# A change to a kernel

A Trainium2 kernel in raw Bass. Each change is traced through the code before it is run; then its result is given, and at the end why.

## The inputs

From the reference program:

~~~python
kernel_name = 'mk_adj_preln_d1_adj_256_335a5b'
_drawn_inputs = setup_inputs
def setup_inputs(seed: int = 0):
    np.random.seed(seed)
    _w = jnp.asarray
    def _rec_inputs():
        import jax
        import jax.numpy as jnp
        _gk = jax.random.key(seed)
        x = -0.000929 + 1 * jax.random.normal(jax.random.fold_in(_gk, 1), (8192, 256), jnp.float32)
        _a = jax.random.bernoulli(jax.random.fold_in(_gk, 2), 0.00390625, (8192, 8192))
        _a = jnp.logical_or(_a, jnp.eye(8192, dtype=bool))
        _af = _a.astype(jnp.float32)
        _af = _af * jax.random.uniform(jax.random.fold_in(_gk, 3), (8192, 8192), jnp.float32, 0.05, 1)
        adj = _af
        return x, adj
    x, adj = _rec_inputs()
    def _L0_gnn_setup():
        import jax, jax.numpy as jnp
        import numpy as np
        N = 4096
        IN = 256
        H = 8
        D = 32
        ALPHA = 0.2
        key = jax.random.key(seed)
        ks = jax.random.split(key, 9)
        xav = lambda k, sh: jax.random.normal(k, sh, jnp.float32) * np.float32(np.sqrt(2.0 / (sh[0] + sh[-1])))
        return {'x': jax.random.normal(ks[0], (N, IN), jnp.float32), 'adj_matrix': jax.random.uniform(ks[1], (N, N), jnp.float32), 'W': xav(ks[2], (H * D, IN)), 'We': xav(ks[3], (H, 1)), 'be': jnp.zeros((H,), jnp.float32), 'a_src': xav(ks[4], (H, D)), 'a_dst': xav(ks[5], (H, D)), 'Wr': xav(ks[6], (H * D, IN)), 'br': jnp.zeros((H * D,), jnp.float32)}
    _L0_gnn_all = _L0_gnn_setup()
    _L0_gnn_in = {k: v for k, v in _L0_gnn_all.items() if k in ('W', 'We', 'be', 'a_src', 'a_dst', 'Wr', 'br', )}
    del _L0_gnn_all
    return {
        "x": x,
        "adj": adj,
        "L0_gnn_W": _L0_gnn_in["W"],
        "L0_gnn_We": _L0_gnn_in["We"],
        "L0_gnn_be": _L0_gnn_in["be"],
        "L0_gnn_a_src": _L0_gnn_in["a_src"],
        "L0_gnn_a_dst": _L0_gnn_in["a_dst"],
        "L0_gnn_Wr": _L0_gnn_in["Wr"],
        "L0_gnn_br": _L0_gnn_in["br"],
    }
def setup_inputs(seed=0):
    import zlib
    import numpy as np
    out = dict(_drawn_inputs(seed))
    spreads = {'L0_gnn_be': (0.0, 0.8), 'L0_gnn_br': (0.0, 0.1)}
    factors = {'L0_gnn_We': 3.947, 'L0_gnn_a_src': 2.776}
    for name, (base, spread) in spreads.items():
        noise = np.random.default_rng([zlib.crc32(name.encode()), seed]).standard_normal(out[name].shape)
        drawn = base * np.exp(spread * noise) if base else spread * noise
        out[name] = jnp.asarray(drawn.astype(out[name].dtype))
    for name, factor in factors.items():
        out[name] = (out[name] * factor).astype(out[name].dtype)
    return out
~~~

## The kernel

This version passes the check below.

~~~python
import concourse.bass as bass
from concourse import mybir
from contextlib import ExitStack
F32 = mybir.dt.float32
BF16 = mybir.dt.bfloat16
U32 = mybir.dt.uint32
I32 = mybir.dt.int32
ALU = mybir.AluOpType
ACT = mybir.ActivationFunctionType
AX = mybir.AxisListType
P = 128
ALPHA = 0.2
EPS = 1e-5
SEG = 256
SLOTS = 64
GS = 8
NG = SLOTS // GS
FIRM = 5
CODE = 8192
PAD = -3.0e38
FLOOR = -5.0e37
CHUNK = 64
MAIN, SLOW = 0, 1
def build(nc, x, adj, W, We, be, a_src, a_dst, Wr, br, out):
    N, IN = x.shape
    H, D = a_src.shape
    E = D + 1
    C = H * E
    RS = IN + H
    T = N // P
    NSEG = N // SEG
    KC = IN // P
    HC = H // KC
    XQ = 4
    CNT = 2048
    NCNT = N // CNT
    NCH = N // CHUNK
    h_rows = nc.dram_tensor("h_rows", (N, C), F32, kind="Internal").ap()
    r_rows = nc.dram_tensor("r_rows", (N, IN), F32, kind="Internal").ap()
    ctx = ExitStack()
    with ctx:
        def sb(name, shape, dt=F32):
            return ctx.enter_context(nc.sbuf_tensor(name, shape, dt))
        def ps(name, shape):
            return ctx.enter_context(nc.psum_tensor(name, shape, F32))
        def sem(name):
            return ctx.enter_context(nc.semaphore(name))
        ident = sb("ident", [P, P])
        ones = sb("ones", [1, P])
        w_nat = sb("w_nat", [P, KC, IN])
        wr_nat = sb("wr_nat", [P, KC, IN])
        w_t = sb("w_t", [P, KC, C])
        wr_t = sb("wr_t", [P, KC, RS])
        a_col = sb("a_col", [P, 2, KC])
        a_diag = sb("a_diag", [P, KC, 2 * H])
        bias_row = sb("bias_row", [1, RS])
        we_row = sb("we_row", [P, H])
        stats = sb("stats", [P, T, 6])
        mom = sb("mom", [P, 3, T])
        rstd = sb("rstd", [P, T])
        nmr = sb("nmr", [P, T])
        hn = sb("hn", [P, 2, IN])
        h_t = sb("h_t", [P, 2, IN])
        h_row = sb("h_row", [P, 2, C])
        r_row = sb("r_row", [P, 2, IN])
        s_src = sb("s_src", [P, T, H])
        gath = sb("gath", [P, SLOTS * C])
        adj_t = sb("adj_t", [P, 2, N])
        seg_i = sb("seg_i", [P, NSEG, 8], I32)
        seg_base = sb("seg_base", [P, NSEG * 8])
        row_i = sb("row_i", [P, 1], I32)
        row_id = sb("row_id", [P, 1])
        top_v = sb("top_v", [P, NSEG * 8])
        top_j = sb("top_j", [P, NSEG * 8], U32)
        col = sb("col", [P, NSEG * 8])
        vpos = sb("vpos", [P, NSEG * 8])
        code = sb("code", [P, NSEG * 8], U32)
        key_hi = sb("key_hi", [P, NSEG * 8], U32)
        key_lo = sb("key_lo", [P, NSEG * 8], U32)
        list_hi = sb("list_hi", [P, SLOTS], U32)
        list_lo = sb("list_lo", [P, SLOTS], U32)
        nb = sb("nb", [P, SLOTS], U32)
        own = sb("own", [P, SLOTS])
        pen = sb("pen", [P, SLOTS])
        vhi = sb("vhi", [P, SLOTS], U32)
        vlist = sb("vlist", [P, SLOTS], U32)
        idx = sb("idx", [P, 2, SLOTS], U32)
        score0 = sb("score0", [P, 2, SLOTS * H])
        sgn = sb("sgn", [P, 2, CNT], BF16)
        npos = sb("npos", [P, 2, NCNT])
        kept = sb("kept", [P, 2])
        junk = sb("junk", [P, NSEG * 8])
        worst = sb("worst", [1, 2])
        cut = sb("cut", [1, 4])
        cum = sb("cum", [1, 4])
        plan = sb("plan", [1, 2, 4], U32)
        flags = sb("flags", [1, T])
        ords = sb("ords", [1, T + 1])
        todo = sb("todo", [1, T, 2], U32)
        z = sb("z", [P, 2, GS * H + H])
        corr = sb("corr", [P, 4, H])
        gmax = sb("gmax", [P, H])
        m = sb("m", [P, 2, H])
        acc = sb("acc", [P, C])
        rden = sb("rden", [P, H])
        r_in = sb("r_in", [P, 2, IN])
        o_buf = sb("o_buf", [P, 2, IN])
        v_in = sb("v_in", [P, CHUNK])
        p_tr = [ps(f"p_tr{i}", [P, IN]) for i in range(2)]
        p_a = [ps(f"p_a{i}", [P, C]) for i in range(2)]
        p_b = [ps(f"p_b{i}", [P, RS]) for i in range(2)]
        p_st = ps("p_st", [P, 2 * P])
        x_sb = gath[:, 0:T * IN].rearrange("p (t c) -> p t c", c=IN)
        slots = gath[:, :].rearrange("p (s c) -> p s c", c=C)
        cells = gath[:, :].rearrange("p (a e) -> p a e", e=E)
        w_in = sem("w_in")
        x_in = [sem(f"x_in{q}") for q in range(XQ)]
        consts = sem("consts")
        diag_ok = sem("diag_ok")
        wtr_ok = sem("wtr_ok")
        wtr_used = sem("wtr_used")
        var_ok = sem("var_ok")
        std_ok = sem("std_ok")
        norm_ok = sem("norm_ok")
        hn_ok = sem("hn_ok")
        tr_ok = sem("tr_ok")
        ht_ok = sem("ht_ok")
        mm_ok = sem("mm_ok")
        hrow_ok = sem("hrow_ok")
        rrow_ok = sem("rrow_ok")
        h_st = [sem(f"h_st{i}") for i in range(2)]
        r_st = [sem(f"r_st{i}") for i in range(2)]
        base_ok = sem("base_ok")
        adj_in = [sem(f"adj_in{i}") for i in range(2)]
        segs_done = sem("segs_done")
        count_ok = sem("count_ok")
        kept_ok = sem("kept_ok")
        worst_tr = sem("worst_tr")
        plan_self = sem("plan_self")
        list_ok = sem("list_ok")
        rows_in = [sem(f"rows_in{g}") for g in range(NG)]
        z_ok = sem("z_ok")
        p_ok = sem("p_ok")
        w_ok = sem("w_ok")
        sum_ok = sem("sum_ok")
        merged = sem("merged")
        r_ld = [sem(f"r_ld{i}") for i in range(2)]
        o_ok = sem("o_ok")
        o_st = [sem(f"o_st{i}") for i in range(2)]
        todo_ok = sem("todo_ok")
        sl_h = sem("sl_h")
        sl_v = sem("sl_v")
        sl_r = sem("sl_r")
        sl_z = sem("sl_z")
        sl_p = sem("sl_p")
        sl_w = sem("sl_w")
        sl_sum = sem("sl_sum")
        sl_free = sem("sl_free")
        sl_o = sem("sl_o")
        sl_st = sem("sl_st")
        passed = {k: sem(f"passed_{k}") for k in ("sp", "pool", "act", "dve", "pe")}
        def wait_reg(eng, name, sm, value):
            eng.wait_ge(sm, value)
            eng.sem_inc(passed[name], 1)
        block = ctx.enter_context(nc.Block())
        @block.sync
        def _(sp):
            for n, (dst, src) in enumerate(((w_nat, W), (wr_nat, Wr))):
                sp.dma_start(dst[:, :, :], src.rearrange("(c p) i -> p c i", p=P)).then_inc(w_in, 16)
            with nc.allow_non_contiguous_dma(reason="small vectors"):
                for n, a in enumerate((a_src, a_dst)):
                    for c in range(KC):
                        sp.dma_start(a_col[:, n, c:c + 1],
                                     a[c * HC:(c + 1) * HC, :].rearrange("h (d o) -> (h d) o", o=1)).then_inc(w_in, 16)
                sp.dma_start(we_row[:, :], We.rearrange("h o -> o h").partition_broadcast(P)).then_inc(w_in, 16)
            sp.dma_start(bias_row[0:1, IN:RS], be.rearrange("(o h) -> o h", o=1)).then_inc(w_in, 16)
            sp.dma_start(bias_row[0:1, 0:IN], br.rearrange("(o h) -> o h", o=1)).then_inc(w_in, 16)
            xt = x.rearrange("(t p) c -> p t c", p=P)
            for q in range(XQ):
                a, b = q * T // XQ, (q + 1) * T // XQ
                sp.dma_start(x_sb[:, a:b, :], xt[:, a:b, :]).then_inc(x_in[q], 16)
            for t in range(2):
                sp.dma_start(adj_t[:, t, :], adj[t * P:(t + 1) * P, :]).then_inc(adj_in[t], 16)
            with sp.Fori(0, T // 2) as i:
                for b in range(2):
                    wait_reg(sp, "sp", hrow_ok, 2 * i + b + 3)
                    sp.dma_start(h_rows[bass.ds((2 * i + b) * P, P), :], h_row[:, b, :]).then_inc(h_st[b], 16)
                    wait_reg(sp, "sp", rrow_ok, 2 * i + b + 3)
                    sp.dma_start(r_rows[bass.ds((2 * i + b) * P, P), :], r_row[:, b, :]).then_inc(r_st[b], 16)
            for b in range(2):
                sp.wait_ge(r_st[b], 16 * (T // 2) + 16)
            def load_r(t, b, n):
                wait_reg(sp, "sp", o_ok, t + 1)
                sp.dma_start(r_in[:, b, :], r_rows[bass.ds(t * P, P), :]).then_inc(r_ld[b], 16)
            def load_adj(t, b):
                wait_reg(sp, "sp", segs_done, t + 1)
                wait_reg(sp, "sp", count_ok, t + 1)
                sp.dma_start(adj_t[:, b, :], adj[bass.ds((t + 2) * P, P), :]).then_inc(adj_in[b], 16)
            def store_o(t, b):
                wait_reg(sp, "sp", o_ok, t + 3)
                sp.dma_start(out[bass.ds(t * P, P), :], o_buf[:, b, :]).then_inc(o_st[b], 16)
            load_r(0, 0, 0)
            load_adj(0, 0)
            with sp.Fori(0, T // 2 - 2) as i:
                for b in range(2):
                    t = 2 * i + 1 + b
                    load_r(t, 1 - b, 0)
                    load_adj(t, 1 - b)
                    store_o(t - 1, b)
            for t in range(T - 3, T):
                load_r(t, t % 2, 0)
                if t + 2 < T:
                    load_adj(t, t % 2)
                store_o(t - 1, (t - 1) % 2)
            store_o(T - 1, (T - 1) % 2)
            for b in range(2):
                sp.wait_ge(o_st[b], 16 * (T // 2) + 16)
            sp.wait_ge(todo_ok, 1)
            with sp.Fori(0, T) as t:
                flag = sp.value_load(todo[0:1, t, 0:1], min_val=0, max_val=1)
                nth = sp.value_load(todo[0:1, t, 1:2], min_val=0, max_val=T)
                with sp.If(flag > 0):
                    wait_reg(sp, "sp", sl_free, nth * NCH + 1)
                    sp.dma_start(r_in[:, 0, :], r_rows[bass.ds(t * P, P), :]).then_inc(sl_r, 16)
                    with sp.Fori(0, NCH) as i:
                        wait_reg(sp, "sp", sl_free, nth * NCH + i + 1)
                        sp.dma_start(slots[:, 0:CHUNK, :],
                                     h_rows[bass.ds(i * CHUNK, CHUNK), :].partition_broadcast(P)).then_inc(sl_h, 16)
                        sp.dma_start(v_in[:, :], adj[bass.ds(t * P, P), bass.ds(i * CHUNK, CHUNK)]).then_inc(sl_v, 16)
                    wait_reg(sp, "sp", sl_o, nth + 1)
                    sp.dma_start(out[bass.ds(t * P, P), :], o_buf[:, 0, :]).then_inc(sl_st, 16)
                    wait_reg(sp, "sp", sl_st, 16 * nth + 32)
        @block.gpsimd
        def _(pool):
            nc.gpsimd.memset(ident[:, :], 0.0).then_inc(base_ok, 1)
            nc.gpsimd.memset(gath[:, T * IN:SLOTS * C], 0.0).then_inc(consts, 1)
            nc.gpsimd.memset(ones[:, :], 1.0).then_inc(consts, 1)
            pool.wait_ge(base_ok, 1)
            nc.gpsimd.affine_select(out=ident[:, :], in_=ident[:, :], compare_op=ALU.not_equal, fill=1.0,
                                    base=0, pattern=[[-1, P]], channel_multiplier=1).then_inc(consts, 1)
            nc.gpsimd.iota(seg_i[:, :, :], [[SEG, NSEG], [0, 8]], base=CODE, channel_multiplier=0).then_inc(base_ok, 1)
            nc.gpsimd.iota(row_i[:, :], [[0, 1]], base=0, channel_multiplier=1).then_inc(base_ok, 1)
            for b in range(2):
                pool.wait_ge(h_st[b], 16 * (T // 2) + 16)
                pool.wait_ge(r_st[b], 16 * (T // 2) + 16)
            def gather(b, s):
                pool.indirect_dma_start(slots[:, s, :], None, h_rows[:, :],
                                        bass.IndirectOffsetOnAxis(ap=idx[:, b, s:s + 1], axis=0)
                                        ).then_inc(rows_in[s // GS], 16)
            def gather_tile(t, b):
                wait_reg(pool, "pool", list_ok, t + 1)
                longest = pool.value_load(plan[0:1, b, 0:1], min_val=0, max_val=SLOTS)
                for s in range(SLOTS):
                    if s < FIRM * GS:
                        if s % GS == 0:
                            wait_reg(pool, "pool", sum_ok, NG * t + s // GS + 1)
                        gather(b, s)
                    else:
                        with pool.If(longest > s):
                            if s % GS == 0:
                                wait_reg(pool, "pool", sum_ok, NG * t + s // GS + 1)
                            gather(b, s)
            with pool.Fori(0, T // 2) as i:
                for b in range(2):
                    gather_tile(2 * i + b, b)
        @block.scalar
        def _(act):
            act.wait_ge(var_ok, 1)
            nc.scalar.activation(rstd[:, :], mom[:, 1, :], ACT.Sqrt).then_inc(std_ok, 1)
            act.wait_ge(norm_ok, 1)
            def norm(t, b):
                wait_reg(act, "act", tr_ok, t + 1)
                nc.scalar.activation(hn[:, b, :], x_sb[:, t, :], ACT.Relu, scale=rstd[:, bass.ds(t, 1)],
                                     bias=nmr[:, bass.ds(t, 1)]).then_inc(hn_ok, 1)
            norm(0, 0)
            def evacuate(t, b, i):
                wait_reg(act, "act", mm_ok, t + 3)
                wait_reg(act, "act", h_st[b], 16 * i + 16)
                nc.scalar.activation(h_row[:, b, :], p_a[b][:, 0:C], ACT.Copy).then_inc(hrow_ok, 1)
            with act.Fori(0, T // 2 - 1) as i:
                for b in range(2):
                    norm(2 * i + b + 1, 1 - b)
                    evacuate(2 * i + b, b, i)
            norm(T - 1, 1)
            evacuate(T - 2, 0, T // 2 - 1)
            evacuate(T - 1, 1, T // 2 - 1)
            def count(t, b, loads):
                wait_reg(act, "act", adj_in[b], loads)
                wait_reg(act, "act", kept_ok, t + 1)
                for q in range(NCNT):
                    if q >= 2:
                        act.drain()
                    nc.scalar.activation(sgn[:, q % 2, :], adj_t[:, b, q * CNT:(q + 1) * CNT], ACT.Relu)
                    act.drain()
                    last = nc.scalar.activation(sgn[:, q % 2, :], sgn[:, q % 2, :], ACT.Sign,
                                                accum_out=npos[:, b, q:q + 1])
                last.then_inc(count_ok, 1)
            def exps(t):
                for g in range(NG):
                    wait_reg(act, "act", z_ok, NG * t + g + 1)
                    nc.scalar.activation(cells[:, g * GS * H:(g + 1) * GS * H, D], z[:, g % 2, 0:GS * H], ACT.Exp)
                    nc.scalar.activation(corr[:, g % 4, :], z[:, g % 2, GS * H:], ACT.Exp).then_inc(p_ok, 1)
            count(0, 0, 16)
            with act.Fori(0, T // 2 - 1) as i:
                count(2 * i + 1, 1, 16 * i + 16)
                exps(2 * i)
                count(2 * i + 2, 0, 16 * i + 32)
                exps(2 * i + 1)
            count(T - 1, 1, 16 * (T // 2))
            exps(T - 2)
            exps(T - 1)
            act.wait_ge(todo_ok, 1)
            with act.Fori(0, T) as t:
                flag = act.value_load(todo[0:1, t, 0:1], min_val=0, max_val=1)
                nth = act.value_load(todo[0:1, t, 1:2], min_val=0, max_val=T)
                with act.If(flag > 0):
                    with act.Fori(0, NCH) as i:
                        wait_reg(act, "act", sl_z, nth * NCH + i + 1)
                        nc.scalar.activation(cells[:, 0:CHUNK * H, D], score0[:, 0, :], ACT.Exp)
                        nc.scalar.activation(corr[:, 0, :], z[:, 0, GS * H:], ACT.Exp).then_inc(sl_p, 1)
        @block.tensor
        def _(pe):
            pe.wait_ge(consts, 3)
            pe.wait_ge(w_in, 16 * (5 + 2 * KC))
            n = 0
            for nat in (w_nat, wr_nat):
                for c in range(KC):
                    for k in range(KC):
                        if n >= 2:
                            pe.wait_ge(wtr_used, n - 1)
                        nc.tensor.transpose(p_tr[n % 2][:, 0:P], nat[:, c, k * P:(k + 1) * P],
                                            ident[:, :]).then_inc(wtr_ok, 1)
                        n += 1
            pe.wait_ge(diag_ok, 1)
            for k in range(KC):
                for c in range(KC):
                    last = nc.tensor.matmul(p_b[k][:, 0:2 * H], w_nat[:, c, k * P:(k + 1) * P], a_diag[:, c, :],
                                            start=(c == 0), stop=(c == KC - 1))
                last.then_inc(wtr_ok, 1)
            pe.wait_ge(wtr_used, n + KC)
            def tr(t, b):
                wait_reg(pe, "pe", hn_ok, t + 1)
                wait_reg(pe, "pe", ht_ok, t + 1)
                for k in range(KC):
                    last = nc.tensor.transpose(p_tr[b][:, k * P:(k + 1) * P], hn[:, b, k * P:(k + 1) * P], ident[:, :])
                last.then_inc(tr_ok, 1)
            tr(0, 0)
            def project(t, b):
                wait_reg(pe, "pe", ht_ok, t + 3)
                wait_reg(pe, "pe", hrow_ok, t + 1)
                wait_reg(pe, "pe", rrow_ok, t + 1)
                for k in range(KC):
                    nc.tensor.matmul(p_a[b][:, :], h_t[:, b, k * P:(k + 1) * P], w_t[:, k, :],
                                     start=(k == 0), stop=(k == KC - 1))
                for k in range(KC):
                    nc.tensor.matmul(p_b[b][:, :], h_t[:, b, k * P:(k + 1) * P], wr_t[:, k, :],
                                     start=(k == 0), stop=False)
                last = nc.tensor.matmul(p_b[b][:, :], ones[0:1, :], bias_row[0:1, :], start=False, stop=True)
                last.then_inc(mm_ok, 1)
            with pe.Fori(0, T // 2 - 1) as i:
                for b in range(2):
                    tr(2 * i + b + 1, 1 - b)
                    project(2 * i + b, b)
            tr(T - 1, 1)
            project(T - 2, 0)
            project(T - 1, 1)
            def turn(t):
                wait_reg(pe, "pe", kept_ok, t + 3)
                nc.tensor.transpose(p_st[0:1, 0:P], kept[:, 0:1], ident[:, :])
                nc.tensor.transpose(p_st[0:1, P:2 * P], kept[:, 1:2], ident[:, :]).then_inc(worst_tr, 1)
            def sums(t):
                for g in range(NG):
                    wait_reg(pe, "pe", merged, NG * t + g + 1)
                    wait_reg(pe, "pe", p_ok, NG * t + g + 2)
                    wait_reg(pe, "pe", w_ok, NG * t + g + 1)
                    for s in range(GS):
                        last = nc.tensor.matmul(p_a[g % 2][:, 0:C], ident[:, :], slots[:, g * GS + s, :],
                                                start=(s == 0), stop=(s == GS - 1))
                    last.then_inc(sum_ok, 1)
            turn(0)
            with pe.Fori(0, T - 1) as t:
                turn(t + 1)
                sums(t)
            sums(T - 1)
            pe.wait_ge(todo_ok, 1)
            with pe.Fori(0, T) as t:
                flag = pe.value_load(todo[0:1, t, 0:1], min_val=0, max_val=1)
                nth = pe.value_load(todo[0:1, t, 1:2], min_val=0, max_val=T)
                with pe.If(flag > 0):
                    with pe.Fori(0, NCH) as i:
                        wait_reg(pe, "pe", sl_p, nth * NCH + i + 1)
                        wait_reg(pe, "pe", sl_w, nth * NCH + i + 1)
                        for s in range(CHUNK):
                            last = nc.tensor.matmul(p_a[0][:, 0:C], ident[:, :], slots[:, s, :],
                                                    start=(s == 0), stop=(s == CHUNK - 1))
                        last.then_inc(sl_sum, 1)
        @block.vector
        def _(v):
            V = nc.vector
            def bc(ap, shape, axis):
                return ap.unsqueeze(axis).broadcast_to(shape)
            for sm, n in ((tr_ok, 2), (ht_ok, 2), (mm_ok, 2), (hrow_ok, 2), (rrow_ok, 2), (kept_ok, 2),
                          (merged, 2), (o_ok, 2), (sum_ok, NG), (p_ok, 1), (sl_free, 1), (sl_st, 16),
                          *((st, 16) for st in (*h_st, *r_st, *o_st))):
                v.sem_inc(sm, n)
            V.memset(a_diag[:, :, :], 0.0)
            V.memset(cum[:, :], 0.0)
            V.memset(z[:, :, :], 0.0)
            V.memset(ords[:, :], 0.0)
            v.wait_ge(w_in, 16 * (5 + 2 * KC))
            v.drain()
            for n in range(2):
                for c in range(KC):
                    for q in range(HC):
                        r = slice(q * D, (q + 1) * D)
                        last = V.tensor_copy(a_diag[r, c, n * H + c * HC + q:n * H + c * HC + q + 1],
                                             a_col[r, n, c:c + 1])
            last.then_inc(diag_ok, 1)
            heads = w_t[:, :, 0:C].rearrange("p k (h e) -> p k h e", e=E)
            n = 0
            for is_r in range(2):
                for c in range(KC):
                    for k in range(KC):
                        v.wait_ge(wtr_ok, n + 1)
                        if is_r:
                            V.tensor_copy(wr_t[:, k, c * P:(c + 1) * P], p_tr[n % 2][:, 0:P]).then_inc(wtr_used, 1)
                        else:
                            V.tensor_copy(heads[:, k, c * HC:(c + 1) * HC, 0:D],
                                          p_tr[n % 2][:, 0:P].rearrange("p (h d) -> p h d", d=D)).then_inc(wtr_used, 1)
                        n += 1
            for k in range(KC):
                v.wait_ge(wtr_ok, n + k + 1)
                V.tensor_copy(wr_t[:, k, IN:RS], p_b[k][:, 0:H])
                V.tensor_copy(heads[:, k, :, D], p_b[k][:, H:2 * H]).then_inc(wtr_used, 1)
            for q in range(XQ):
                v.wait_ge(x_in[q], 16)
                with v.Fori(q * T // XQ, (q + 1) * T // XQ) as t:
                    V.bn_stats(stats[:, t, :], x_sb[:, t, :])
            v.drain()
            V.tensor_tensor(mom[:, 0, :], stats[:, :, 1], stats[:, :, 4], ALU.add)
            V.tensor_tensor(mom[:, 1, :], stats[:, :, 2], stats[:, :, 5], ALU.add)
            V.tensor_tensor(mom[:, 2, :], stats[:, :, 1], stats[:, :, 4], ALU.subtract)
            v.drain()
            V.tensor_tensor(mom[:, 2, :], mom[:, 2, :], mom[:, 2, :], ALU.mult)
            V.tensor_scalar(mom[:, 0, :], mom[:, 0, :], 0.5, None, ALU.mult)
            V.tensor_scalar(mom[:, 1, :], mom[:, 1, :], 1.0 / IN, EPS, ALU.mult, ALU.add)
            v.drain()
            V.scalar_tensor_tensor(mom[:, 1, :], mom[:, 2, :], 0.25, mom[:, 1, :], ALU.mult, ALU.add).then_inc(var_ok, 1)
            v.wait_ge(std_ok, 1)
            V.reciprocal(rstd[:, :], rstd[:, :])
            v.drain()
            V.scalar_tensor_tensor(nmr[:, :], mom[:, 0, :], -1.0, rstd[:, :], ALU.mult, ALU.mult).then_inc(norm_ok, 1)
            with v.Fori(0, T // 2) as i:
                for b in range(2):
                    t = 2 * i + b
                    wait_reg(v, "dve", tr_ok, t + 3)
                    wait_reg(v, "dve", mm_ok, t + 1)
                    V.tensor_copy(h_t[:, b, :], p_tr[b][:, :]).then_inc(ht_ok, 1)
                    wait_reg(v, "dve", mm_ok, t + 3)
                    wait_reg(v, "dve", r_st[b], 16 * i + 16)
                    V.tensor_copy(s_src[:, t, :], p_b[b][:, IN:RS])
                    V.tensor_tensor(r_row[:, b, :], p_b[b][:, 0:IN], x_sb[:, t, :], ALU.add).then_inc(rrow_ok, 1)
            v.wait_ge(base_ok, 3)
            V.tensor_copy(seg_base[:, :], seg_i[:, :, :].rearrange("p n k -> p (n k)"))
            V.tensor_copy(row_id[:, :], row_i[:, :])
            def f(ap):
                return ap.bitcast(F32)
            def pack(t, b, loads):
                wait_reg(v, "dve", adj_in[b], loads)
                for n in range(NSEG):
                    V.max(top_v[:, 8 * n:8 * n + 8], adj_t[:, b, n * SEG:(n + 1) * SEG])
                v.drain()
                for n in range(NSEG):
                    last = V.max_index(top_j[:, 8 * n:8 * n + 8], top_v[:, 8 * n:8 * n + 8],
                                       adj_t[:, b, n * SEG:(n + 1) * SEG])
                last.then_inc(segs_done, 1)
                v.drain()
                V.tensor_tensor(col[:, :], top_j[:, :], seg_base[:, :], ALU.add)
                V.tensor_scalar(vpos[:, :], top_v[:, :], 0.0, None, ALU.max)
                V.tensor_scalar(junk[:, :], top_v[:, :], 0.0, 0.0, ALU.is_gt, ALU.add, accum_out=kept[:, 0:1])
                v.drain()
                V.scalar_tensor_tensor(code[:, :], vpos[:, :], 0.0, col[:, :], ALU.is_gt, ALU.mult)
                wait_reg(v, "dve", count_ok, t + 1)
                V.tensor_reduce(kept[:, 1:2], npos[:, b, :], axis=AX.X, op=ALU.add)
                v.drain()
                V.tensor_scalar(key_hi[:, :], code[:, :], 16, None, ALU.logical_shift_left)
                V.tensor_tensor(kept[:, 1:2], kept[:, 1:2], kept[:, 0:1], ALU.not_equal)
                v.drain()
                V.scalar_tensor_tensor(kept[:, 1:2], kept[:, 0:1], float(SLOTS), kept[:, 1:2],
                                       ALU.is_gt, ALU.max).then_inc(kept_ok, 1)
                bits = vpos[:, :].bitcast(U32)
                V.scalar_tensor_tensor(key_lo[:, :], bits, 0xFFFF, key_hi[:, :], ALU.bitwise_and, ALU.bitwise_or)
                v.drain()
                V.scalar_tensor_tensor(key_hi[:, :], bits, 16, key_hi[:, :], ALU.logical_shift_right, ALU.bitwise_or)
                v.drain()
                for r in range(NG):
                    s = slice(8 * r, 8 * r + 8)
                    for lst, key in ((list_hi, key_hi), (list_lo, key_lo)):
                        V.max(f(lst[:, s]), f(key[:, :]))
                    if r < NG - 1:
                        v.drain()
                        for lst, key in ((list_hi, key_hi), (list_lo, key_lo)):
                            V.match_replace(f(key[:, :]), f(lst[:, s]), f(key[:, :]), 0.0)
                    v.drain()
                V.tensor_scalar(nb[:, :], list_hi[:, :], 16, CODE - 1, ALU.logical_shift_right, ALU.bitwise_and)
                V.tensor_scalar(vhi[:, :], list_hi[:, :], 0xFFFF, 16, ALU.bitwise_and, ALU.logical_shift_left)
                V.tensor_scalar(own[:, :], f(list_hi[:, :]), 0.0, row_id[:, 0:1], ALU.is_equal, ALU.mult)
                V.tensor_scalar(pen[:, :], f(list_hi[:, :]), 0.0, PAD, ALU.is_equal, ALU.mult)
                v.drain()
                V.scalar_tensor_tensor(vlist[:, :], list_lo[:, :], 0xFFFF, vhi[:, :], ALU.bitwise_and, ALU.bitwise_or)
                V.tensor_tensor(idx[:, b, :], nb[:, :], own[:, :], ALU.add)
                V.tensor_scalar(row_id[:, :], row_id[:, :], float(P), None, ALU.add)
                v.drain()
                s3 = [P, SLOTS, H]
                s0 = score0[:, b, :].rearrange("p (s h) -> p s h", h=H)
                V.tensor_tensor(s0, bc(f(vlist[:, :]), s3, 2), bc(we_row[:, :], s3, 1), ALU.mult)
                v.drain()
                V.tensor_tensor(s0, s0, s_src[:, bass.ds(t, 1), :].broadcast_to(s3), ALU.add)
                v.drain()
                V.tensor_tensor(s0, s0, bc(pen[:, :], s3, 2), ALU.add)
                wait_reg(v, "dve", worst_tr, t + 1)
                V.tensor_reduce(worst[:, :], p_st[0:1, :].rearrange("p (a q) -> p a q", q=P), axis=AX.X, op=ALU.max)
                v.drain()
                V.tensor_copy(flags[0:1, bass.ds(t, 1)], worst[:, 1:2])
                V.tensor_scalar(cut[:, 0:1], worst[:, 0:1], float(SLOTS), None, ALU.min)
                v.drain()
                for n, g in enumerate(range(FIRM, NG)):
                    V.tensor_scalar(cut[:, n + 1:n + 2], cut[:, 0:1], float(-GS * g), 0.0, ALU.add, ALU.max)
                v.drain()
                V.tensor_scalar(cut[:, 1:], cut[:, 1:], float(GS), 16.0, ALU.min, ALU.mult)
                v.drain()
                V.tensor_tensor(cum[:, 1:], cum[:, 1:], cut[:, 1:], ALU.add)
                V.tensor_copy(cum[:, 0:1], cut[:, 0:1])
                v.drain()
                V.tensor_copy(plan[:, b, :], cum[:, :]).then_inc(list_ok, 1)
            def score(t, b, g, arrived):
                wait_reg(v, "dve", rows_in[g], arrived)
                zz = z[:, g % 2, 0:GS * H]
                V.tensor_tensor(zz, score0[:, b, g * GS * H:(g + 1) * GS * H],
                                cells[:, g * GS * H:(g + 1) * GS * H, D], ALU.add)
                v.drain()
                V.scalar_tensor_tensor(zz, zz, ALPHA, zz, ALU.mult, ALU.max)
                v.drain()
                V.tensor_reduce(gmax[:, :], zz.rearrange("p (s h) -> p h s", h=H), axis=AX.X, op=ALU.max)
                v.drain()
                if g == 0:
                    V.tensor_scalar(m[:, 0, :], gmax[:, :], FLOOR, None, ALU.max)
                else:
                    V.tensor_tensor(m[:, g % 2, :], gmax[:, :], m[:, (g - 1) % 2, :], ALU.max)
                v.drain()
                if g:
                    V.tensor_tensor(z[:, g % 2, GS * H:], m[:, (g - 1) % 2, :], m[:, g % 2, :], ALU.subtract)
                z3 = zz.rearrange("p (s h) -> p s h", h=H)
                V.tensor_tensor(z3, z3, bc(m[:, g % 2, :], [P, GS, H], 1), ALU.subtract).then_inc(z_ok, 1)
            def weigh(t, g):
                wait_reg(v, "dve", p_ok, NG * t + g + 2)
                a = slice(g * GS * H, (g + 1) * GS * H)
                V.tensor_tensor(cells[:, a, 0:D], cells[:, a, 0:D],
                                cells[:, a, D:E].broadcast_to([P, GS * H, D]), ALU.mult).then_inc(w_ok, 1)
            def merge(t, g):
                wait_reg(v, "dve", sum_ok, NG * t + g + 1 + NG)
                if g == 0:
                    V.tensor_copy(acc[:, :], p_a[0][:, 0:C]).then_inc(merged, 1)
                    return
                v.drain()
                a3 = acc[:, :].rearrange("p (h e) -> p h e", e=E)
                V.tensor_tensor(a3, a3, bc(corr[:, g % 4, :], [P, H, E], 2), ALU.mult)
                v.drain()
                V.tensor_tensor(acc[:, :], acc[:, :], p_a[g % 2][:, 0:C], ALU.add).then_inc(merged, 1)
            def attend(t, b, i):
                plan_regs = [v.value_load(plan[0:1, b, n:n + 1], min_val=0, max_val=SLOTS if n == 0 else 16 * GS * T)
                             for n in range(1 + NG - FIRM)]
                longest = plan_regs[0]
                wait_reg(v, "dve", p_ok, NG * t + 1)
                for g in range(NG + 2):
                    if g < FIRM:
                        score(t, b, g, (t + 1) * 16 * GS)
                    elif g < NG:
                        with v.If(longest > g * GS):
                            score(t, b, g, plan_regs[1 + g - FIRM])
                        with v.Else():
                            v.drain().then_inc(z_ok, 1)
                    q = g - 1
                    if 0 <= q < FIRM:
                        weigh(t, q)
                    elif FIRM <= q < NG:
                        with v.If(longest > q * GS):
                            weigh(t, q)
                        with v.Else():
                            v.drain().then_inc(w_ok, 1)
                    q = g - 2
                    if 0 <= q < FIRM:
                        merge(t, q)
                    elif FIRM <= q < NG:
                        with v.If(longest > q * GS):
                            merge(t, q)
                        with v.Else():
                            v.drain().then_inc(merged, 1)
                v.drain()
                wait_reg(v, "dve", r_ld[b], 16 * i + 16)
                wait_reg(v, "dve", o_st[b], 16 * i + 16)
                finish(b, o_ok)
            def finish(b, done):
                a3 = acc[:, :].rearrange("p (h e) -> p h e", e=E)
                V.reciprocal(rden[:, :], a3[:, :, D])
                v.drain()
                V.tensor_tensor(o_buf[:, b, :].rearrange("p (h d) -> p h d", d=D), a3[:, :, 0:D],
                                bc(rden[:, :], [P, H, D], 2), ALU.mult)
                v.drain()
                V.tensor_tensor(o_buf[:, b, :], o_buf[:, b, :], r_in[:, b, :], ALU.add).then_inc(done, 1)
            v.drain()
            pack(0, 0, 16)
            with v.Fori(0, T // 2 - 1) as i:
                pack(2 * i + 1, 1, 16 * i + 16)
                attend(2 * i, 0, i)
                pack(2 * i + 2, 0, 16 * i + 32)
                attend(2 * i + 1, 1, i)
            pack(T - 1, 1, 16 * (T // 2))
            attend(T - 2, 0, T // 2 - 1)
            attend(T - 1, 1, T // 2 - 1)
            v.drain()
            V.tensor_tensor_scan(ords[0:1, 1:], flags[0:1, :], flags[0:1, :], 0.0, ALU.add, ALU.bypass)
            V.tensor_copy(todo[0:1, :, 0], flags[0:1, :])
            v.drain()
            V.tensor_copy(todo[0:1, :, 1], ords[0:1, 0:T]).then_inc(todo_ok, 1)
            v.wait_ge(p_ok, NG * T + 1)
            v.wait_ge(sum_ok, NG * T + NG)
            v.wait_ge(todo_ok, 1)
            with v.Fori(0, T) as t:
                flag = v.value_load(todo[0:1, t, 0:1], min_val=0, max_val=1)
                nth = v.value_load(todo[0:1, t, 1:2], min_val=0, max_val=T)
                with v.If(flag > 0):
                    V.memset(m[:, 0, :], FLOOR)
                    V.memset(acc[:, :], 0.0)
                    with v.Fori(0, NCH) as i:
                        n = nth * NCH + i
                        s3 = [P, CHUNK, H]
                        s0 = score0[:, 0, :].rearrange("p (s h) -> p s h", h=H)
                        a3 = acc[:, :].rearrange("p (h e) -> p h e", e=E)
                        wait_reg(v, "dve", sl_v, 16 * n + 16)
                        V.tensor_tensor(s0, bc(v_in[:, :], s3, 2), bc(we_row[:, :], s3, 1), ALU.mult)
                        V.tensor_scalar(pen[:, :], v_in[:, :], 0.0, PAD, ALU.is_le, ALU.mult)
                        v.drain()
                        V.tensor_tensor(s0, s0, s_src[:, bass.ds(t, 1), :].broadcast_to(s3), ALU.add)
                        wait_reg(v, "dve", sl_h, 16 * n + 16)
                        v.drain()
                        V.tensor_tensor(score0[:, 0, :], score0[:, 0, :], cells[:, 0:CHUNK * H, D], ALU.add)
                        v.drain()
                        V.tensor_tensor(s0, s0, bc(pen[:, :], s3, 2), ALU.add)
                        v.drain()
                        V.scalar_tensor_tensor(s0, s0, ALPHA, s0, ALU.mult, ALU.max)
                        v.drain()
                        V.tensor_reduce(gmax[:, :], s0.rearrange("p s h -> p h s"), axis=AX.X, op=ALU.max)
                        v.drain()
                        V.tensor_tensor(m[:, 1, :], gmax[:, :], m[:, 0, :], ALU.max)
                        v.drain()
                        V.tensor_tensor(z[:, 0, GS * H:], m[:, 0, :], m[:, 1, :], ALU.subtract)
                        v.drain()
                        V.tensor_copy(m[:, 0, :], m[:, 1, :])
                        V.tensor_tensor(s0, s0, bc(m[:, 1, :], s3, 1), ALU.subtract).then_inc(sl_z, 1)
                        wait_reg(v, "dve", sl_p, n + 1)
                        V.tensor_tensor(cells[:, :, 0:D], cells[:, :, 0:D],
                                        cells[:, :, D:E].broadcast_to([P, CHUNK * H, D]), ALU.mult).then_inc(sl_w, 1)
                        V.tensor_tensor(a3, a3, bc(corr[:, 0, :], [P, H, E], 2), ALU.mult)
                        wait_reg(v, "dve", sl_sum, n + 1)
                        v.drain()
                        V.tensor_tensor(acc[:, :], acc[:, :], p_a[0][:, 0:C], ALU.add).then_inc(sl_free, 1)
                    v.drain()
                    wait_reg(v, "dve", sl_r, 16 * nth + 16)
                    wait_reg(v, "dve", sl_st, 16 * nth + 16)
                    finish(0, sl_o)
                    v.drain()
_INS = ["x", "adj", "L0_gnn_W", "L0_gnn_We", "L0_gnn_be", "L0_gnn_a_src", "L0_gnn_a_dst", "L0_gnn_Wr", "L0_gnn_br"]
def kernel(**inputs):
    import numpy as _np
    import concourse.bacc as _bacc
    from concourse import mybir as _mybir
    from concourse.bass_utils import run_bass_kernel_spmd as _run
    nc = _bacc.Bacc("TRN2", target_bir_lowering=False, num_devices=1)
    arrays, args = {}, []
    for name in _INS:
        a = _np.ascontiguousarray(inputs[name])
        arrays[f"in_{name}_dram"] = a
        args.append(nc.dram_tensor(f"in_{name}_dram", a.shape, _mybir.dt.from_np(a.dtype), kind="ExternalInput").ap())
    args.append(nc.dram_tensor("out_0_dram", inputs["x"].shape, _mybir.dt.float32, kind="ExternalOutput").ap())
    build(nc, *args)
    r = _run(nc, [arrays], core_ids=[0])
    return r.results[0]["out_0_dram"]
~~~

## The check

Each version is built for the chip and then run in the instruction-level simulator with its race detector on. The run must end, and the outputs must be finite and agree with the reference within bounds. A version can fail by a data race, a semaphore race, a deadlock, NaN or inf, wrong values, a read of memory that it has not written, or a refusal by the build. The simulator fills memory that was never written with NaN and refuses most reads of bytes that still belong to an earlier tile.

## Change 1, to the kernel above

~~~diff
--- before.py
+++ after.py
@@ -486,7 +486,7 @@
                 V.tensor_scalar(key_hi[:, :], code[:, :], 16, None, ALU.logical_shift_left)
                 V.tensor_tensor(kept[:, 1:2], kept[:, 1:2], kept[:, 0:1], ALU.not_equal)
                 v.drain()
-                V.scalar_tensor_tensor(kept[:, 1:2], kept[:, 0:1], float(SLOTS), kept[:, 1:2],
+                V.scalar_tensor_tensor(kept[:, 1:2], kept[:, 0:1], 51.5, kept[:, 1:2],
                                        ALU.is_gt, ALU.max).then_inc(kept_ok, 1)
                 bits = vpos[:, :].bitcast(U32)
                 V.scalar_tensor_tensor(key_lo[:, :], bits, 0xFFFF, key_hi[:, :], ALU.bitwise_and, ALU.bitwise_or)
~~~

### Trace

1. The diff has one hunk, in `pack`. The immediate of the `scalar_tensor_tensor` that writes `kept[:, 1:2]` goes from `float(SLOTS)` = 64.0 to 51.5. Buffer, shape, operands and `kept_ok` are unchanged. What moves is the value that `turn` transposes, `worst[:, 1:2]`, `flags`, `ords` and `todo`.

2. Is the instruction legal? An fp32 immediate with `is_gt`, then `max` against a 0/1 column, is the same form as before. The column is 1 when a row has 52 or more positives, or when the counts disagree. `worst[:, 0:1]`, `cut`, `cum` and `plan` come from `kept[:, 0:1]`, so the gather counts do not move.

3. Does any row reach 52? Each row holds Bernoulli(1/256) over 8192 columns plus the diagonal: mean about 33, deviation about 5.7. 52 is about 3.3 deviations up, roughly one row in a thousand, so about ten of 8192 rows. Several of the 64 tiles become flagged. Before, 65 neighbours were out of reach, and only a 256-wide segment with more than 8 positives could flag a tile: about 0.3 such segments expected in all. The dense path may never have run in the passing version; now it will.

4. Are the dense path's values right? Absent edges get `PAD`; after leaky ReLU they are -6e37, below `FLOOR` = -5e37, so exp gives 0. Chunks without a neighbour have `corr` = exp(0) = 1. At the first real neighbour, `FLOOR - m` gives a correction of 0. The result is the same softmax and is finite.

5. Semaphores of the dense path, nth = 0: `sl_free` starts at 1 and SP waits for 1 at i=0, 2 at i=1, 65 at i=64, 128 at i=127. Each vector chunk ends with +1, reaching 129. At nth = 1 the first wait is 129: met. `sl_st` starts at 16, the store makes 32, SP waits for 32; the vector waits 16, then 32. `sl_o` is 1, then 2. `sl_h` and `sl_v` have one DMA in flight each. No deadlock.

6. Inside a chunk, `score0` is rewritten after `sl_p` of the previous chunk; `p_a[0]` is read after `sl_sum` and rewritten after the next `sl_w`; `slots` is overwritten only after `sl_free`, behind `sl_sum`. These places close.

7. Entry to the dense path: who last touched `slots`? SP waits `o_st`, `todo_ok >= 1` and `sl_free >= 1`, the last met by the vector's initial increment. Then it writes `slots[:, 0:CHUNK, :]`, all 64 slots. Readers from tile 63 are the matmuls of `sums(T - 1)`, groups 0 to 7. Does `todo_ok` cover group 7? It is incremented by the vector after `attend(T - 1, ...)`. There `merge(t, 7)`, which holds the wait on `sum_ok`, runs only under `v.If(longest > 56)`; otherwise `v.drain().then_inc(merged, 1)`, with no wait on PE. The longest row of 128 is typically near 48, so group 7 is skipped by the vector, and perhaps group 6.

8. PE does not skip: `sums` runs all eight groups. Group 7 at t=63 needs `merged >= 512`; initial 2 plus 8*63+6 = 510 makes 512, so merges 6 and 7 are not needed. Its read has no path back to SP. ACT is the same: `exps(T - 1)` writes the D cells of group 7, while the skipped `weigh` never waits `p_ok`.

9. Do later waits close it? `v.wait_ge(p_ok, NG * T + 1)` and `v.wait_ge(sum_ok, NG * T + NG)` stand after the copy that increments `todo_ok`. They hold back the vector only; SP may already issue its load. The `o_st` wait follows `o_ok`, again from the vector alone. The Trainium skill's overview says that engines run independently and meet only through semaphores. The last store may delay SP long enough in practice, but orders nothing.

10. Weighing: values and semaphore counts of the dense path hold. The newly exercised entry has an SP DMA write of slots 56 to 63 unordered with PE reads, and with ACT writes, from tile 63. A detector that works by ordering should report it. What remains open is whether the passing run already took this path, or whether elapsed time hides the overlap. The forecast is a data race.

Verdict before the run: it fails with a data race (chance of passing: 40 in 100).

### Result

The version failed with a data race.

~~~text
RaceCondition: Single-core race (core 0)
WRITE(gath) without proper synchronization with prior op READ(gath) which is PE instruction #4669, but this WRITE is only synchronized with PE instructions through #4668. The current op is SDMA packets on HWDGE queue of SP (qSPDynamicHW) engines 0,1,2,3,4,5,6,7,8,9,10,11,12,13,14,15 (#334 on engine 0).
Prior Instruction I-1754 :  PE Matmult out=[dt.float32@p_a0_set:[[264, 128], [1, 264]]] in=[dt.float32@gath_set+12672:[[16896, 128], [1, 264]], dt.float32@ident_set:[[128, 128], [1, 128]]] start_tensor_calc=True stop_tensor_calc=False tile_size=(128, 128) tile_position=(0, 0) 
Current Instruction I-289 :  SP DMACopy out=[dt.float32@gath_set:[[16896, 128], [8448, 2], [1, 8448]], R64[SP_bcreg0_lo:SP_bcreg0_hi]] in=[dt.float32@h_rows_set:R[SP_tmp_287][[0, 128], [8448, 2], [1, 8448]], R64[SP_bcreg0_lo:SP_bcreg0_hi]] queue=qSPDynamicHW mode=Copy oob_is_err=True cce_op=AluOpType.bypass single_packet=False ant_dge_precooked=True  update:S[sl_h]+=16
~~~

## Trying a fix

Steps 7 to 9 found this. I-289 is the SP load incrementing `sl_h`; I-1754 (PE #4669) reads `gath` offset 12672 = 48 × 264, the first matmul of group 6. Coverage ends at #4668. `todo_ok` must follow both final waits.

~~~diff
--- before.py
+++ after.py
@@ -623,7 +623,7 @@
             V.tensor_copy(todo[0:1, :, 0], flags[0:1, :])
             v.drain()
-            V.tensor_copy(todo[0:1, :, 1], ords[0:1, 0:T]).then_inc(todo_ok, 1)
             v.wait_ge(p_ok, NG * T + 1)
             v.wait_ge(sum_ok, NG * T + NG)
+            V.tensor_copy(todo[0:1, :, 1], ords[0:1, 0:T]).then_inc(todo_ok, 1)
             v.wait_ge(todo_ok, 1)
             with v.Fori(0, T) as t:
~~~

`sum_ok` reaches 8 + 512 = 520 and `p_ok` 1 + 512 = 513 without needing `todo_ok`, so the moved waits end. SP's load then follows every PE read and ACT write of the sparse path, skipped groups included. No count changes and the 51.5 threshold stays. The remaining risk is a second fault inside the dense path, hidden until now; its chunk handshakes and its second entry appear closed. Chance of passing: 88 in 100.

The patched version passed the check.

The run confirms that the two existing waits, placed before the `todo_ok` increment, close the reported race, and that no second fault of the dense path shows on these inputs; the patched version was not run on a chip. The patch cures the order. It gives up only the chance for SP to enter the dense branch while skipped groups are still being summed; the 51.5 threshold stays.

## Why change 1 failed

The deciding rule comes from the code and from the Trainium skill's overview: engines meet only through semaphores, so `todo_ok` can release SP for other engines' accesses only if they are ordered before its increment, by the vector's own waits or by what those waits follow. A skipped `merge` waits for none, while `sums` and `exps` run every group. The kernel before the change has the same lines; on the same inputs it also skips group 6 in tile 63, so a dense load would have raised the same report. Its pass therefore shows that its threshold of 64 left every flag at 0 and that no dense load was issued.

On a chip the reported read feeds sums that no `merge` uses. Late `exps` writes into the D cells of the freshly loaded slots could spoil scores, but whether timing ever allows it is not settled.

The trace in hindsight. The forecast of a data race was right, and steps 7 to 9 decided it. Step 10 is too narrow in "write of slots 56 to 63": the reported read is of slot 48, so groups 6 and 7, slots 48 to 63, are exposed, as step 7 had allowed with "perhaps group 6". The recounts hold: 2 + 510 = 512 for `merged`, 129 for `sl_free`, about 0.3 overfull segments. The failing run settles that the path is taken and that elapsed time does not satisfy the detector. The ACT writes of step 8 are a second unordered access behind the same `todo_ok`, and the patched version orders them through the `p_ok` wait. Its pass also bears out steps 4 to 6 on these inputs.

To carry over. When a changed threshold opens a rarely taken path that reuses a buffer, check that its first write, through its release semaphore or another wait, follows every engine's last access to the buffer, including groups for which one engine skips its waits while another still runs them.
